# A change to a kernel

A Trainium2 kernel in raw Bass. Each change is traced through the code before it is run; then its result is given, and at the end why.

## The inputs

From the reference program:

~~~python
kernel_name = 'mk_xattn_ffn_d1_seqx_r8_776fa1'
_drawn_inputs = setup_inputs
def setup_inputs(seed: int=0):
    np.random.seed(seed)
    _w = jnp.asarray
    def _rec_inputs():
        import jax
        import jax.numpy as jnp
        _rk = jax.random.key(seed)
        x = 7.22e-05 + 1 * jax.random.normal(jax.random.fold_in(_rk, 1), (16, 128, 256), jnp.float32)
        _lenS = 128 - jax.random.randint(jax.random.fold_in(_rk, 7), (16,), 0, max(1, 128 // 4) + 1, jnp.int32)
        _lenS2 = 128 - jax.random.randint(jax.random.fold_in(_rk, 8), (16,), 0, max(1, 128 // 4) + 1, jnp.int32)
        _ctx_512P = jax.random.normal(jax.random.fold_in(_rk, 11), (16, 16, 64), jnp.float32)
        _ctx_512c = jax.random.dirichlet(jax.random.fold_in(_rk, 511), 0.3 * jnp.ones((16,), jnp.float32), (16, 128))
        _ctx_512t = jnp.einsum('bsk,bkd->bsd', _ctx_512c, _ctx_512P)
        _ctx_512t = _ctx_512t * jax.lax.rsqrt(jnp.mean(jnp.square(_ctx_512t)) + 1e-12) * 0.953939
        ctx_512 = -0.000514642 + 1.00011 * (_ctx_512t + 0.3 * jax.random.normal(jax.random.fold_in(_rk, 611), (16, 128, 64), jnp.float32))
        return (x, ctx_512)
    x, ctx_512 = _rec_inputs()
    def _L0_xattn_setup():
        import jax, jax.numpy as jnp
        import numpy as np
        import math
        NUM_Q_HEADS = 32
        NUM_KV_HEADS = 8
        key = jax.random.key(seed)
        k1, k2, k3 = jax.random.split(key, 3)
        B, S, E = (2, 256, 256)
        kv_E = NUM_KV_HEADS * (E // NUM_Q_HEADS)
        q = jax.random.normal(k1, (B, S, E), dtype=jnp.float32)
        k = jax.random.normal(k2, (B, S, kv_E), dtype=jnp.float32)
        v = jax.random.normal(k3, (B, S, kv_E), dtype=jnp.float32)
        return {'q': q, 'k': k, 'v': v}
    _L0_xattn_all = _L0_xattn_setup()
    _L0_xattn_in = {k: v for k, v in _L0_xattn_all.items() if k in ()}
    del _L0_xattn_all
    def _L0_ffn_setup():
        import jax, jax.numpy as jnp
        import numpy as np
        NUM_ACT = 2
        key = jax.random.key(seed)
        k1, k2, k3, k4, k5 = jax.random.split(key, 5)
        B, S, D, I, E = (4, 64, 256, 512, 8)
        x = jax.random.normal(k1, (B, S, D), dtype=jnp.float32)
        gate_w = jax.random.normal(k2, (E, D), dtype=jnp.float32) * 0.02
        w1 = jax.random.normal(k3, (E, I, D), dtype=jnp.float32) * 0.02
        w2 = jax.random.normal(k4, (E, D, I), dtype=jnp.float32) * 0.02
        w3 = jax.random.normal(k5, (E, I, D), dtype=jnp.float32) * 0.02
        return {'x': x, 'gate_w': gate_w, 'w1': w1, 'w2': w2, 'w3': w3}
    _L0_ffn_all = _L0_ffn_setup()
    _L0_ffn_in = {k: v for k, v in _L0_ffn_all.items() if k in ('gate_w', 'w1', 'w2', 'w3')}
    del _L0_ffn_all
    return {'x': x, 'ctx_512': ctx_512, 'L0_ffn_gate_w': _L0_ffn_in['gate_w'], 'L0_ffn_w1': _L0_ffn_in['w1'], 'L0_ffn_w2': _L0_ffn_in['w2'], 'L0_ffn_w3': _L0_ffn_in['w3']}
def setup_inputs(seed=0):
    import zlib
    import numpy as np
    out = dict(_drawn_inputs(seed))
    spreads = {}
    factors = {'L0_ffn_gate_w': 5.254, 'L0_ffn_w1': 4.615, 'L0_ffn_w2': 4.568, 'L0_ffn_w3': 4.567}
    for name, (base, spread) in spreads.items():
        noise = np.random.default_rng([zlib.crc32(name.encode()), seed]).standard_normal(out[name].shape)
        drawn = base * np.exp(spread * noise) if base else spread * noise
        out[name] = jnp.asarray(drawn.astype(out[name].dtype))
    for name, factor in factors.items():
        out[name] = (out[name] * factor).astype(out[name].dtype)
    return out
~~~

## The kernel

This version passes the check below. Parts that the changes do not touch are left out, as marked.

~~~python
from contextlib import ExitStack
import concourse.bass as bass
from concourse import mybir
from concourse.bass import IndirectOffsetOnAxis
ALU = mybir.AluOpType
ACT = mybir.ActivationFunctionType
AX = mybir.AxisListType
F32 = mybir.dt.float32
BF16 = mybir.dt.bfloat16
F32R = mybir.dt.float32r
I32 = mybir.dt.int32
U32 = mybir.dt.uint32
P = 128
B, D, KV, G, HD = 16, 256, 8, 4, 8
H = KV * G
T = B * P
E, F, TOPK = 8, 512, 2
KC, FC = D // P, F // P
EPS = 1e-5
SCALE = 1.0 / float(HD) ** 0.5
TERMS = [(0, 0), (0, 1), (0, 2), (1, 0), (1, 1), (2, 0)]
QK_ROWS = len(TERMS) * HD
QKM_ROWS = QK_ROWS + 3
VW = HD + 1
OT = KV * VW
REGION = T + P
RW = D + 2
NT = (TOPK * T + E * (P - 1)) // P
C_ID, C_TRI, C_ONE, C_IOTA, C_BASE, C_TILE, C_END = 0, 128, 256, 384, 392, 400, 400 + NT
def constants():
    import numpy as np
    c = np.zeros((P, C_END), np.float32)
    p = np.arange(P)
    c[:, C_ID:C_ID + P] = np.eye(P)
    c[:, C_TRI:C_TRI + P] = p[:, None] < p[None, :]
    c[:, C_ONE:C_ONE + P] = 1.0
    c[:, C_IOTA:C_IOTA + E] = np.arange(E)
    c[:, C_BASE:C_BASE + E] = np.arange(E) * REGION
    c[:, C_TILE:C_TILE + NT] = np.arange(NT)
    i = (np.arange(B + 1)[None, :] * P + p[:, None]).astype(np.int32)
    return c, i
def build(nc, x, kT, v, gateT, w1T, w3T, w2T, cf, ci, out):
    kparts_d = nc.dram_tensor("kparts_d", (3, P, KV * P), BF16, kind="Internal").ap()
    qparts_d = nc.dram_tensor("qparts_d", (B, 3, D, P), BF16, kind="Internal").ap()
    slots_d = nc.dram_tensor("slots_d", (E * REGION + P, RW), F32, kind="Internal").ap()
    with ExitStack() as ctx:
        attention = ExitStack()
        def sb(name, shape, dt=F32):
            return ctx.enter_context(nc.sbuf_tensor(name, shape, dt))
        def sb1(name, shape, dt=F32):
            return attention.enter_context(nc.sbuf_tensor(name, shape, dt))
        def sem(name):
            return ctx.enter_context(nc.semaphore(name))
        def sems(name, n):
            return [sem(f"{name}{i}") for i in range(n)]
# ... lines 56 to 102 left out
        xn2T = sb1("xn2T", [P, 2, KC, P])
        lg = sb1("lg", [P, E])
        top = sb1("top", [P, 8])
        topi = sb1("topi", [P, 8], U32)
# ... lines 107 to 125 left out
        bank = [ctx.enter_context(nc.psum_tensor(f"bank{i}", [P, 512], F32)) for i in range(8)]
        ps_s = bank[0:2]
        ps_e = bank[2:4]
        ps_o = bank[4:6]
        ps_a, ps_b = bank[6], bank[7]
        ps_h1, ps_h3 = bank[0:2], bank[2:4]
        ps_g, ps_y, ps_x = bank[4], bank[5], bank[6]
# ... lines 133 to 148 left out
        x2_ready, row_copied, tok_put = sem("x2_ready"), sem("row_copied"), sem("tok_put")
        xT2_ready, xT2_read, lg_ready, route = sem("xT2_ready"), sem("xT2_read"), sem("lg_ready"), sem("route")
        w_exp, w_step, hot_done = sem("w_exp"), sem("w_step"), sem("hot_done")
        seen_ready, rank_ready, pos_step = sem("seen_ready"), sem("rank_ready"), sem("pos_step")
# ... lines 153 to 158 left out
        LN, ROOT, ROUTE, POS, DST, TABLE = 5, 8, 6, 3, 1, 14
        W_PIECES = 8
        SPLIT = 512
        N_SPLIT = 2 * E * KC * F // SPLIT
        SPLITS = {i: [i - 1] for i in range(1, B - 2)}
        SPLITS.update({B - 2: [13, 20, 21, 22, 23], B - 1: [14, 24, 25, 26, 27],
                       B: [15, 16, 17, 18, 19, 28], B + 1: [29, 30, 31]})
        def split_column(m):
            return m // (N_SPLIT // 2), (m % (N_SPLIT // 2)) * SPLIT
        def tile_loop(engine, tile):
            for j in range(3):
                tile(j, j % 2)
            with engine.Fori(0, (NT - 5) // 2) as h:
                tile(h * 2 + 3, 1)
                tile(h * 2 + 4, 0)
            for j in range(NT - 2, NT):
                tile(j, j % 2)
        def known_below(j, n):
            return isinstance(j, int) and j < n
        def pair_count(j, u):
            return (j - u) * 8
        def pad_experts(engine, first):
            engine.wait_ge(table, DST)
            for e in range(first, E, 2):
                r = engine.value_load(dst[0:1, e:e + 1], min_val=e * REGION, max_val=e * REGION + T)
                engine.dma_start(slots_d[bass.ds(r, P), :], pad[:, :]).then_inc(pads_out, 16)
        block = ctx.enter_context(nc.Block())
        @block.sync
        def _(sp):
# ... lines 188 to 196 left out
            def stack_k():
                sp.wait_ge(kparts_out, 16)
                kd = kparts_d.rearrange("j (b d) n -> j d b n", d=HD)
                for i, (_, j) in enumerate(TERMS):
                    sp.dma_start(kst[i * HD:(i + 1) * HD, :, :], kd[j]).then_inc(kst_in, 16)
            def load_x(b):
                sp.wait_ge(ln1, LN * (b - 1))
                sp.dma_start(xin[:, b % 2, :], x[b * P:(b + 1) * P, :]).then_inc(in_x[b % 2], 16)
            def load_res(b):
                if b >= 2:
                    sp.wait_ge(x2_ready, b - 1)
                sp.dma_start(xres[:, b % 2, :], x[b * P:(b + 1) * P, :]).then_inc(in_res[b % 2], 16)
            def store_x2(b):
                sp.wait_ge(x2_ready, b + 1)
                sp.dma_start(out[b * P:(b + 1) * P, :], x2[:, b % 2, :]).then_inc(x2_out[b % 2], 16)
            def write_q(b):
                sp.wait_ge(q_res, 2 * b + 2)
                sp.dma_start(qparts_d[b].rearrange("j (c p) s -> p j c s", c=KC),
                             qp[:, b % 2].rearrange("p j (c s) -> p j c s", c=KC))\
                    .then_inc(qparts_out[b % 2], 16)
            def stack_q(b):
                sp.wait_ge(qparts_out[b % 2], 16 * (b // 2 + 1))
                if b >= 3:
                    sp.wait_ge(e_ready, 8 * (b - 2))
                if b == 0:
                    sp.wait_ge(kparts_out, 16)
                qd = qparts_d[b].rearrange("j (h d) s -> j d h s", d=HD)
                for i, (j, _) in enumerate(TERMS):
                    sp.dma_start(qst[i * HD:(i + 1) * HD, b % 3, :, :], qd[j]).then_inc(qst_in[b % 3], 16)
            def lay_neg(b):
                sp.wait_ge(negT_read, b + 1)
                if b >= 3:
                    sp.wait_ge(e_ready, 8 * (b - 2))
                sp.dma_start(qst[QK_ROWS:QKM_ROWS, b % 3, :, :],
                             negT[:, b % 2, :]).then_inc(neg_in[b % 3], 16)
            def load_w13(n):
                w, c = n // W_PIECES, n % W_PIECES * (E * KC * F // W_PIECES)
                if n >= 2:
                    sp.wait_ge(in_w13[n % 2], 16 * (n // 2))
                sp.dma_start(w13[:, w, c:c + E * KC * F // W_PIECES],
                             (w1T, w3T)[w][:, c:c + E * KC * F // W_PIECES]).then_inc(in_w13[n % 2], 16)
            def load_w2(n):
                c = n * (E * FC * D // W_PIECES)
                sp.dma_start(w2[:, c:c + E * FC * D // W_PIECES], w2T[:, c:c + E * FC * D // W_PIECES])\
                    .then_inc(in_w2, 16)
# ... lines 242 to 244 left out
            for i in range(-2, B + 1):
                if 0 <= i + 2 < B:
                    stack_q(i + 2)
                for b in range(2 if i == -2 else i + 5, min(i + 6, B)):
                    load_x(b)
                if 0 <= i < B:
# ... lines 251 to 265 left out
            def load_tile(j, u):
                r = sp.value_load(row0[0:1, bass.ds(j, 1)], min_val=0, max_val=E * REGION)
                if known_below(j, 1):
                    sp.wait_ge(pads_out, 16 * (E + 2))
                    for v_ in range(2):
                        sp.wait_ge(rows_out[v_], 16 * B)
                        sp.wait_ge(x2_out[v_], 16 * B // 2)
                if not known_below(j, 2):
                    sp.wait_ge(xT_ready, j - 1)
                    sp.wait_ge(meta_done, j - 1)
                sp.dma_start(xs[:, u, :], slots_d[bass.ds(r, P), :]).then_inc(xs_in[u], 16)
            tile_loop(sp, load_tile)
        @block.gpsimd
        def _(pool):
# ... lines 280 to 286 left out
            def put_v(b):
                if b == 0:
                    pool.wait_ge(in_v, 16)
                if b >= 2:
                    pool.wait_ge(pv_done, 8 * (b - 1))
                pool.tensor_copy(vb[:, b % 2, :, 0:HD], vnat[:, b]).then_inc(v_ready, 1)
            def add_res(b):
                pool.wait_ge(y_step, 2 * b + 2)
                pool.wait_ge(in_res[b % 2], 16 * (b // 2 + 1))
                if b >= 2:
                    pool.wait_ge(x2_out[b % 2], 16 * (b // 2))
                    pool.wait_ge(ln2, LN * (b - 1))
                pool.tensor_tensor(x2[:, b % 2, :], att[:, b % 2, :], xres[:, b % 2, :], ALU.add)\
                    .then_inc(x2_ready, 1)
            def put_token(b):
                if b >= 2:
                    pool.wait_ge(rows_out[b % 2], 32 * (b // 2))
                for k in range(TOPK):
                    pool.tensor_copy(rows[:, b % 2, k, D:D + 1].bitcast(I32), tok_id[:, b:b + 1])\
                        .then_inc(tok_put, 1)
            def add_seen(b):
                pool.wait_ge(route, ROUTE * b + 6)
                pool.wait_ge(seen_ready, b + 1)
                if b >= 1:
                    pool.wait_ge(rank_ready, b)
                pool.tensor_tensor(seen[:, (b + 1) % 2, :], seen[:, b % 2, :], hotb[:, b % 2, :], ALU.add)\
                    .then_inc(seen_ready, 1)
            def scatter(b):
                pool.wait_ge(pos_step, POS * b + 3)
                pool.wait_ge(row_copied, b + 1)
                pool.wait_ge(w_step, 3 * b + 3)
                pool.wait_ge(tok_put, 2 * b + 2)
                for k in range(TOPK):
                    pool.indirect_dma_start(
                        slots_d, IndirectOffsetOnAxis(ap=slot[:, b % 2, k:k + 1], axis=0),
                        rows[:, b % 2, k, :], None).then_inc(rows_out[b % 2], 16)
# ... lines 323 to 356 left out
            def add_out(j, u):
                pool.wait_ge(y2_read, j + 1)
                pool.wait_ge(meta_done, j + 1)
                pool.indirect_dma_start(
                    out, IndirectOffsetOnAxis(ap=meta[:, u, 0:1].bitcast(I32), axis=0),
                    ys[:, u, :], None, compute_op=ALU.add).then_inc(added[u], 16)
                pool.wait_ge(added[u], pair_count(j, u) + 16)
# ... lines 364 to 366 left out
        def _(pe):
            pe.wait_ge(in_id, 16)
            def q_transpose(b):
                pe.wait_ge(ln1, LN * b + LN)
                if b >= 6:
                    pe.wait_ge(pos_step, POS * (b - 6) + 1)
                elif b >= 3:
                    pe.wait_ge(negT_read, b - 2)
                elif b >= 1:
                    pe.wait_ge(q_res, 2 * b - 1)
                for c in range(KC):
                    m = pe.transpose(ps_a[:, c * P:(c + 1) * P], xn1[:, b % 2, c * P:(c + 1) * P], ident)
                m.then_inc(qT_ready, 1)
            def score_group(b, g):
                if g == 0:
                    pe.wait_ge(qst_in[b % 3], 16 * len(TERMS) * (b // 3 + 1))
                    if b == 0:
                        pe.wait_ge(kst_in, 16 * (len(TERMS) + 3))
                if 8 * b + g >= 2:
                    pe.wait_ge(max_done, 8 * b + g - 1)
                for h in range(G * g, G * g + G):
                    m = pe.matmul(ps_s[g % 2][:, (h % G) * P:(h % G + 1) * P], qst[0:QK_ROWS, b % 3, h, :],
                                  kst[0:QK_ROWS, b, g * P:(g + 1) * P], start=True, stop=True)
                m.then_inc(s_ready, 1)
            def neg_transpose(b):
                pe.wait_ge(neg_step, 4 * b + 4)
                if b == 0:
                    pe.wait_ge(const_b, 3)
                if b + 2 < B:
                    pe.wait_ge(q_res, 2 * (b + 2) + 1)
                else:
                    pe.wait_ge(pos_step, POS * (b - 4) + 1)
                pe.transpose(ps_a[0:3 * H, 0:P // 2].bitcast(BF16), negp[:, b % 2].rearrange("p j h -> p (j h)"),
                             identb[:, :]).then_inc(negT_ready, 1)
            def e_products(b, k):
                if k == 0:
                    pe.wait_ge(neg_in[b % 3], 16 * (b // 3 + 1))
                if 8 * b + k >= 2:
                    pe.wait_ge(exp_done, 8 * b + k - 1)
                pe.matmul(ps_e[k % 2][:, :], kst[0:QKM_ROWS, b, k * P:(k + 1) * P],
                          qst[0:QKM_ROWS, b % 3, k * G:(k + 1) * G, :].rearrange("p h s -> p (h s)"),
                          start=True, stop=True).then_inc(e_ready, 1)
            def pv(b, k):
                if k == 0:
                    pe.wait_ge(v_ready, b + 1)
                    if b >= 2:
                        pe.wait_ge(oT_read, b - 1)
                pe.wait_ge(exp_done, 8 * b + k + 1)
                pe.matmul(ps_o[b % 2][0:OT, :], vblk[:, b % 2, k * OT:(k + 1) * OT], prob[:, k % 4, :],
                          start=(k == 0), stop=(k == KV - 1)).then_inc(pv_done, 1)
            def y_transpose(b):
                pe.wait_ge(oT_read, b + 1)
                if b >= 1:
                    pe.wait_ge(route, ROUTE * (b - 1) + 1)
                for g in range(G):
                    m = pe.transpose(ps_b[:, g * OT:(g + 1) * OT], oT[:, b % 2, g * P:(g + 1) * P],
                                     ident[0:OT, 0:OT])
                m.then_inc(y_ready, 1)
            def x2_transpose(b):
                pe.wait_ge(ln2, LN * b + LN)
                pe.wait_ge(y_step, 2 * b + 2)
                for c in range(KC):
                    m = pe.transpose(ps_b[:, c * P:(c + 1) * P], rows[:, b % 2, 0, c * P:(c + 1) * P], ident)
                m.then_inc(xT2_ready, 1)
            def logits(b):
                pe.wait_ge(xT2_read, b + 1)
                if b == 0:
                    pe.wait_ge(in_small, 32)
                for c in range(KC):
                    m = pe.matmul(ps_b[:, 0:E], xn2T[:, b % 2, c, :], gate[:, c, :],
                                  start=(c == 0), stop=(c == KC - 1))
                m.then_inc(lg_ready, 1)
            def ranks(b):
                pe.wait_ge(route, ROUTE * b + 6)
                pe.wait_ge(seen_ready, b + 1)
                if b + 3 < B:
                    pe.wait_ge(negT_read, b + 4)
                else:
                    pe.wait_ge(pos_step, POS * (b - 1) + 1)
                pe.matmul(ps_a[:, 0:E], trib[:, :], hotb[:, b % 2, :], start=True, stop=False)
                pe.matmul(ps_a[:, 0:E], onesb[:, :], seen[:, b % 2, :], start=False, stop=True)\
                    .then_inc(rank_ready, 1)
            for i in range(-3, B + 2):
                for k in range(KV):
                    if 0 <= i < B:
                        e_products(i, k)
                    if k == 0 and 0 <= i - 1 < B:
                        pv(i - 1, KV - 1)
                    if k == 1 and 0 <= i + 3 < B:
                        q_transpose(i + 3)
                    if k == 1 and 0 <= i - 2 < B:
                        x2_transpose(i - 2)
                    if k == 2 and 0 <= i - 2 < B:
                        logits(i - 2)
                    if k == 3 and 0 <= i - 1 < B:
                        y_transpose(i - 1)
                    if k < 4 and 0 <= i + 1 < B:
                        score_group(i + 1, k + 4)
                    if k >= 4 and 0 <= i + 2 < B:
                        score_group(i + 2, k - 4)
                    if k == 5 and 0 <= i + 1 < B:
                        neg_transpose(i + 1)
                    if k == 6 and 0 <= i - 2 < B:
                        ranks(i - 2)
                    if k >= 1 and 0 <= i < B:
                        pv(i, k - 1)
            pe.matmul(ps_b[:, 0:E], onesb[:, :], seen[:, (B - 1) % 2, :], start=True, stop=False)
            pe.matmul(ps_b[:, 0:E], onesb[:, :], hotb[:, (B - 1) % 2, :], start=False, stop=True)\
                .then_inc(cnt_ready, 1)
            pe.wait_ge(table, TABLE)
            pe.wait_ge(in_w2, 16 * W_PIECES)
            pe.wait_ge(lo_done, N_SPLIT)
            def tile_transpose(j, u):
                pe.wait_ge(xs_in[u], pair_count(j, u) + 16)
                if not known_below(j, 1):
                    pe.wait_ge(xhi_done, j)
                    pe.wait_ge(xlo_done, j)
                for c in range(KC):
                    m = pe.transpose(ps_x[:, c * P:(c + 1) * P], xs[:, u, c * P:(c + 1) * P], ident)
                m.then_inc(xT_ready, 1)
            def tile_h(j, u, w, e, bank_, done, used):
                pe.wait_ge(xhi_done, j + 1)
                if not known_below(j, 2):
                    pe.wait_ge(used, j - 1)
                for x_, w_ in ((xhi, whi), (xhi, wlo), (xlo, whi)):
                    if x_ is xlo:
                        pe.wait_ge(xlo_done, j + 1)
                    for c in range(KC):
                        m = pe.matmul(bank_[u][:, :], x_[:, u, c * P:(c + 1) * P],
                                      w_[:, w, bass.ds(e * (KC * F) + c * F, F)],
                                      start=(w_ is whi and x_ is xhi and c == 0), stop=(x_ is xlo and c == KC - 1))
                m.then_inc(done, 1)
            def g_transpose(j, u):
                pe.wait_ge(g_done, j + 1)
                if not known_below(j, 1):
                    pe.wait_ge(gT_read, j)
                for c in range(FC):
                    m = pe.transpose(ps_g[:, c * P:(c + 1) * P], gat[:, u, c * P:(c + 1) * P], ident)
                m.then_inc(gT_ready, 1)
            def tile_y(j, u, e):
                pe.wait_ge(gT_read, j + 1)
                if not known_below(j, 1):
                    pe.wait_ge(y2_read, j)
                for c in range(FC):
                    m = pe.matmul(ps_y[:, 0:D], gT[:, c, :], w2[:, bass.ds(e * (FC * D) + c * D, D)],
                                  start=(c == 0), stop=(c == FC - 1))
                m.then_inc(y2_ready, 1)
            def expert(j):
                return pe.value_load(texp[0:1, bass.ds(j, 1)], min_val=0, max_val=E - 1)
            def tile(j, u):
                e = expert(j)
                tile_h(j, u, 0, e, ps_h1, h1_ready, sil_done)
                if not known_below(j, 1):
                    g_transpose(j - 1, 1 - u)
                tile_h(j, u, 1, e, ps_h3, h3_ready, g_done)
                if not (isinstance(j, int) and j == NT - 1):
                    tile_transpose(j + 1, 1 - u)
                if not known_below(j, 1):
                    tile_y(j - 1, 1 - u, expert(j - 1))
            tile_transpose(0, 0)
            tile_loop(pe, tile)
            g_transpose(NT - 1, (NT - 1) % 2)
            tile_y(NT - 1, (NT - 1) % 2, expert(NT - 1))
        @block.scalar
        def _(act):
            act.dma_start(kin, kT).then_inc(in_k, 16)
            act.dma_start(cst[:, :], cf).then_inc(in_id, 16)
            act.wait_ge(in_k, 16)
            act.activation(kp[:, 0, :], kin, ACT.Copy).then_inc(k_split, 1)
            act.wait_ge(k_split, 2)
            act.activation(kp[:, 1, :], kres, ACT.Copy).then_inc(k_split, 1)
            def exps(b, k):
                n = 8 * b + k
                act.wait_ge(e_ready, n + 1)
                if n >= 4:
                    act.wait_ge(pv_done, n - 3)
                act.activation(prob[:, k % 4, :], ps_e[k % 2][:, :], ACT.Exp, scale=SCALE).then_inc(exp_done, 1)
            def q_part1(b):
                act.wait_ge(qT_ready, b + 1)
                if b >= 2:
                    act.wait_ge(qparts_out[b % 2], 16 * (b // 2))
                act.activation(qp[:, b % 2, 0, :], ps_a[:, 0:D], ACT.Copy).then_inc(q_part, 1)
            def q_part2(b):
                act.wait_ge(q_res, 2 * b + 1)
                act.activation(qp[:, b % 2, 1, :], qres[:, b % 2, :], ACT.Copy).then_inc(q_part, 1)
            def copy_oT(b):
                act.wait_ge(pv_done, 8 * b + 8)
                if b >= 2:
                    act.wait_ge(y_ready, b - 1)
                act.activation(oT[:, b % 2, :], ps_o[b % 2][0:OT, :], ACT.Copy).then_inc(oT_read, 1)
            def copy_x2T(b):
                act.wait_ge(xT2_ready, b + 1)
                if b >= 2:
                    act.wait_ge(lg_ready, b - 1)
                act.activation(xn2T[:, b % 2].rearrange("p c s -> p (c s)"), ps_b[:, 0:D], ACT.Copy)\
                    .then_inc(xT2_read, 1)
            def copy_negT(b):
                act.wait_ge(negT_ready, b + 1)
                if b >= 2:
                    act.wait_ge(neg_in[(b - 2) % 3], 16 * ((b - 2) // 3 + 1))
                act.activation(negT[:, b % 2, :], ps_a[0:3 * H, 0:P // 2].bitcast(BF16), ACT.Copy)\
                    .then_inc(negT_read, 1)
            def copy_row(b):
                act.wait_ge(ln2, LN * b + LN)
                act.activation(rows[:, b % 2, 1, 0:D], rows[:, b % 2, 0, 0:D], ACT.Copy).then_inc(row_copied, 1)
            def split_hi(m):
                w, c = split_column(m)
                piece, r = m // 2, (m % 16) // 4
                act.wait_ge(in_w13[piece % 2], 16 * (piece // 2 + 1))
                if w == 0:
                    act.wait_ge(e_ready, 8 * (m + 1))
                elif r < 3:
                    act.wait_ge(e_ready, 8 * (max(b for b in range(B) if b % 3 == r) + 1))
                else:
                    act.wait_ge(pv_done, 8 * B)
                act.activation(whi[:, w, c:c + SPLIT], w13[:, w, c:c + SPLIT], ACT.Copy).then_inc(hi_done, 1)
            def weight_exp(b):
                act.wait_ge(route, ROUTE * b + 3)
                if b >= 1:
                    act.wait_ge(w_step, 3 * b)
                act.activation(dlt[:, 1:2], dlt[:, 0:1], ACT.Exp).then_inc(w_exp, 1)
            for i in range(-3, B + 2):
                todo = list(SPLITS.get(i, []))
                for k in range(KV):
                    if 0 <= i < B:
                        exps(i, k)
                    if todo and (k in (3, 4, 7) or i == B + 1) and not (i == B and k == 3):
                        for _ in range(len(todo) if k == 7 or i == B + 1 else 2):
                            if todo:
                                split_hi(todo.pop(0))
                    if k == 0 and 0 <= i - 1 < B:
                        copy_oT(i - 1)
                    if k == 1 and 0 <= i + 3 < B:
                        q_part1(i + 3)
                    if k == 1 and 0 <= i - 2 < B:
                        copy_x2T(i - 2)
                    if k == 2 and 0 <= i - 2 < B:
                        copy_row(i - 2)
                    if k == 3 and 0 <= i + 3 < B:
                        q_part2(i + 3)
                    if k == 5 and 0 <= i + 1 < B:
                        copy_negT(i + 1)
                    if k == 6 and 0 <= i - 2 < B:
                        weight_exp(i - 2)
            def copy_xhi(j, u):
                act.wait_ge(xT_ready, j + 1)
                if not known_below(j, 2):
                    act.wait_ge(h3_ready, j - 1)
                act.activation(xhi[:, u, :], ps_x[:, 0:D], ACT.Copy).then_inc(xhi_done, 1)
            def silu(j, u):
                act.wait_ge(h1_ready, j + 1)
                if not known_below(j, 1):
                    act.wait_ge(g_done, j)
                act.activation(sil, ps_h1[u][:, :], ACT.Silu).then_inc(sil_done, 1)
            def copy_gT(j):
                act.wait_ge(gT_ready, j + 1)
                if not known_below(j, 1):
                    act.wait_ge(y2_ready, j)
                act.activation(gT.rearrange("p c s -> p (c s)"), ps_g[:, :], ACT.Copy).then_inc(gT_read, 1)
            def tile(j, u):
                silu(j, u)
                if not known_below(j, 1):
                    copy_gT(j - 1)
                if not (isinstance(j, int) and j == NT - 1):
                    copy_xhi(j + 1, 1 - u)
            pad_experts(act, 1)
            act.wait_ge(table, TABLE)
            copy_xhi(0, 0)
            tile_loop(act, tile)
            copy_gT(NT - 1)
            act.wait_ge(added[0], 16 * ((NT + 1) // 2))
            act.wait_ge(added[1], 16 * (NT // 2))
        @block.vector
        def _(dve):
            def statistics(src, n, b, done):
                dve.bn_stats(stat[:, n, 0:6], src).then_inc(done, 1)
                dve.wait_ge(done, LN * b + 1)
                dve.bn_aggr(mv[:, n, :], stat[:, n, 0:6]).then_inc(done, 1)
                dve.wait_ge(done, LN * b + 2)
                dve.tensor_scalar(rs[:, n, 0:1], mv[:, n, 1:2], EPS, None, ALU.add).then_inc(done, 1)
                dve.wait_ge(done, LN * b + 3)
                dve.tensor_scalar(rs[:, n, 1:2].bitcast(I32), rs[:, n, 0:1].bitcast(I32), -0.5, float(0x5F3759DF),
                                  ALU.mult, ALU.add).then_inc(done, 1)
            def statistics1(b):
                dve.wait_ge(in_x[b % 2], 16 * (b // 2 + 1))
                statistics(xin[:, b % 2, :], 0, b, ln1)
            def apply1(b):
                dve.wait_ge(root1, ROOT * (b + 1))
                if b >= 2:
                    dve.wait_ge(qT_ready, b - 1)
                dve.tensor_scalar(xn1[:, b % 2, :], xin[:, b % 2, :], mv[:, 0, 0:1], rs[:, 0, 1:2],
                                  ALU.subtract, ALU.mult).then_inc(ln1, 1)
            def statistics2(b):
                dve.wait_ge(x2_ready, b + 1)
                statistics(x2[:, b % 2, :], 1, b, ln2)
            def apply2(b):
                dve.wait_ge(root2, ROOT * (b + 1))
                if b >= 2:
                    dve.wait_ge(rows_out[b % 2], 32 * (b // 2))
                    dve.wait_ge(xT2_ready, b - 1)
                dve.tensor_scalar(rows[:, b % 2, 0, 0:D], x2[:, b % 2, :], mv[:, 1, 0:1], rs[:, 1, 1:2],
                                  ALU.subtract, ALU.mult).then_inc(ln2, 1)
            def q_residual1(b):
                dve.wait_ge(q_part, 2 * b + 1)
                dve.tensor_tensor(qres[:, b % 2, :], ps_a[:, 0:D], qp[:, b % 2, 0, :], ALU.subtract)\
                    .then_inc(q_res, 1)
            def q_residual2(b):
                dve.wait_ge(q_part, 2 * b + 2)
                dve.tensor_tensor(qp[:, b % 2, 2, :], qres[:, b % 2, :], qp[:, b % 2, 1, :], ALU.subtract)\
                    .then_inc(q_res, 1)
            def maxima(b, g):
                dve.wait_ge(s_ready, 8 * b + g + 1)
                dve.tensor_reduce(negm[:, b % 2, g * G:(g + 1) * G],
                                  ps_s[g % 2][:, :].rearrange("p (h t) -> p h t", h=G), AX.X, ALU.max,
                                  negate=True).then_inc(max_done, 1)
            def split_neg(b):
                dve.wait_ge(max_done, 8 * b + 8)
                if b >= 2:
                    dve.wait_ge(negT_ready, b - 1)
                m, r, q = negm[:, b % 2, :], negr[:, b % 2, :], negp[:, b % 2]
                dve.tensor_copy(q[:, 0, :], m).then_inc(neg_step, 1)
                dve.wait_ge(neg_step, 4 * b + 1)
                dve.tensor_tensor(r, m, q[:, 0, :], ALU.subtract).then_inc(neg_step, 1)
                dve.wait_ge(neg_step, 4 * b + 2)
                dve.tensor_copy(q[:, 1, :], r).then_inc(neg_step, 1)
                dve.wait_ge(neg_step, 4 * b + 3)
                dve.tensor_tensor(q[:, 2, :], r, q[:, 1, :], ALU.subtract).then_inc(neg_step, 1)
            def normalise(b):
                dve.wait_ge(y_ready, b + 1)
                y = ps_b[:, 0:G * OT].rearrange("p (g k c) -> p g k c", g=G, k=KV)
                r = rden[:, :].rearrange("p (g k) -> p g k", g=G)
                dve.reciprocal(r, y[:, :, :, HD]).then_inc(y_step, 1)
                dve.wait_ge(y_step, 2 * b + 1)
                if b >= 2:
                    dve.wait_ge(x2_ready, b - 1)
                dve.tensor_tensor(att[:, b % 2, :].rearrange("p (k g d) -> p g k d", g=G, d=HD),
                                  y[:, :, :, 0:HD], r[:, :, :, None].broadcast_to((P, G, KV, HD)), ALU.mult)\
                    .then_inc(y_step, 1)
            def choose(b):
                dve.wait_ge(lg_ready, b + 1)
                n = ROUTE * b
                dve.tensor_copy(lg[:, :], ps_b[:, 0:E]).then_inc(route, 1)
                dve.wait_ge(route, n + 1)
                dve.max(top[:, :], lg[:, :]).then_inc(route, 1)
                dve.wait_ge(route, n + 2)
                if b >= 1:
                    dve.wait_ge(w_exp, b)
                dve.tensor_tensor(dlt[:, 0:1], top[:, 1:2], top[:, 0:1], ALU.subtract).then_inc(route, 1)
                dve.max_index(topi[:, :], top[:, :], lg[:, :]).then_inc(route, 1)
                dve.wait_ge(route, n + 4)
                dve.tensor_copy(topf[:, :], topi[:, 0:TOPK]).then_inc(route, 1)
                dve.wait_ge(route, n + 5)
                if b >= 2:
                    dve.wait_ge(seen_ready, b)
                    dve.wait_ge(rank_ready, b - 1)
                hk = hot[:, b % 2]
                dve.tensor_tensor(hk, cst[:, None, C_IOTA:C_IOTA + E].broadcast_to((P, TOPK, E)),
                                  topf[:, :, None].broadcast_to((P, TOPK, E)), ALU.is_equal).then_inc(hot_done, 1)
                dve.wait_ge(hot_done, b + 1)
                dve.tensor_tensor(hotb[:, b % 2, :], hk[:, 0, :], hk[:, 1, :], ALU.add).then_inc(route, 1)
            def split_lo(i, first, n):
                for at, m in list(enumerate(sum(SPLITS.values(), []))):
                    if m in SPLITS.get(i, [])[first:first + n]:
                        w, c = split_column(m)
                        dve.wait_ge(hi_done, at + 1)
                        dve.tensor_tensor(wlo[:, w, c:c + SPLIT], w13[:, w, c:c + SPLIT],
                                          whi[:, w, c:c + SPLIT], ALU.subtract).then_inc(lo_done, 1)
            def weigh(b):
                dve.wait_ge(w_exp, b + 1)
                if b >= 2:
                    dve.wait_ge(rows_out[b % 2], 32 * (b // 2))
                dve.tensor_scalar(dlt[:, 2:3], dlt[:, 1:2], 1.0, None, ALU.add).then_inc(w_step, 1)
                dve.wait_ge(w_step, 3 * b + 1)
                dve.reciprocal(rows[:, b % 2, 0, D + 1:D + 2], dlt[:, 2:3]).then_inc(w_step, 1)
                dve.wait_ge(w_step, 3 * b + 2)
                dve.tensor_tensor(rows[:, b % 2, 1, D + 1:D + 2], dlt[:, 1:2], rows[:, b % 2, 0, D + 1:D + 2],
                                  ALU.mult).then_inc(w_step, 1)
            def place(b):
                dve.wait_ge(rank_ready, b + 1)
                n = POS * b
                dve.tensor_tensor(pos[:, :], ps_a[:, 0:E], cst[:, C_BASE:C_BASE + E], ALU.add).then_inc(pos_step, 1)
                dve.wait_ge(pos_step, n + 1)
                dve.tensor_tensor(posk[:, :, :], hot[:, b % 2], pos[:, None, :].broadcast_to((P, TOPK, E)), ALU.mult)\
                    .then_inc(pos_step, 1)
                dve.wait_ge(pos_step, n + 2)
                if b >= 2:
                    dve.wait_ge(rows_out[b % 2], 32 * (b // 2))
                with nc.allow_low_precision(reason="slot numbers are whole and below 2**24"):
                    dve.tensor_reduce(slot[:, b % 2, :], posk[:, :, :], AX.X, ALU.add).then_inc(pos_step, 1)
            dve.memset(onesb[:, :], 1.0).then_inc(const_b, 1)
            statistics1(0)
            dve.wait_ge(k_split, 1)
            dve.tensor_tensor(kres, kin, kp[:, 0, :], ALU.subtract).then_inc(k_split, 1)
            apply1(0)
            dve.wait_ge(k_split, 3)
            dve.tensor_tensor(kp[:, 2, :], kres, kp[:, 1, :], ALU.subtract).then_inc(k_split, 1)
            dve.wait_ge(in_id, 16)
            dve.tensor_copy(identb[:, :], ident).then_inc(const_b, 1)
            dve.tensor_copy(trib[:, :], cst[:, C_TRI:C_TRI + P]).then_inc(const_b, 1)
            for i in range(-3, B + 3):
                if 0 <= i + 1 < B:
                    maxima(i + 1, 4)
                if 0 <= i + 4 < B:
                    statistics1(i + 4)
                if 0 <= i + 1 < B:
                    maxima(i + 1, 5)
                if 0 <= i + 3 < B:
                    q_residual1(i + 3)
                if 0 <= i + 1 < B:
                    maxima(i + 1, 6)
                if i >= B - 2:
                    split_lo(i, 0, 2 if i <= B else 9)
                if 0 <= i - 2 < B:
                    choose(i - 2)
                if 0 <= i + 1 < B:
                    maxima(i + 1, 7)
                    split_neg(i + 1)
                if 0 <= i - 1 < B:
                    normalise(i - 1)
                split_lo(i, 0 if i < B - 2 else 2, 1 if i <= B else 0)
                if 0 <= i + 2 < B:
                    maxima(i + 2, 0)
                if 0 <= i + 3 < B:
                    q_residual2(i + 3)
                if 0 <= i - 1 < B:
                    statistics2(i - 1)
                if 0 <= i + 2 < B:
                    maxima(i + 2, 1)
                if 0 <= i + 4 < B:
                    apply1(i + 4)
                if 0 <= i + 2 < B:
                    maxima(i + 2, 2)
                if B - 2 <= i <= B:
                    split_lo(i, 3, 9)
                if 0 <= i - 2 < B:
                    weigh(i - 2)
                if 0 <= i + 2 < B:
                    maxima(i + 2, 3)
                if 0 <= i - 2 < B:
                    place(i - 2)
                if 0 <= i - 1 < B:
                    apply2(i - 1)
            step = [0]
            def link(ins):
                step[0] += 1
                ins.then_inc(table, 1)
                dve.wait_ge(table, step[0])
            dve.wait_ge(cnt_ready, 1)
            bc = (P, NT, E)
            link(dve.tensor_tensor(dst[:, :], ps_b[:, 0:E], cst[:, C_BASE:C_BASE + E], ALU.add))
            link(dve.tensor_scalar(cnti[:, 0, :], ps_b[:, 0:E], float(P - 1), None, ALU.add))
            link(dve.tensor_scalar(cnti[:, 1, :], cnti[:, 0, :], 7, None, ALU.arith_shift_right))
            link(dve.tensor_copy(ntl[:, :], cnti[:, 1, :]))
            link(dve.tensor_tensor_scan(cum[:, :], cst[:, C_ONE:C_ONE + E], ntl[:, :], 0.0, ALU.mult, ALU.add))
            tiles = cst[:, C_TILE:C_TILE + NT]
            link(dve.tensor_tensor(ge[:, :, :], tiles[:, :, None].broadcast_to(bc),
                                   cum[:, None, :].broadcast_to(bc), ALU.is_ge))
            link(dve.tensor_tensor(gn[:, :, :], ge[:, :, :], ntl[:, None, :].broadcast_to(bc), ALU.mult))
            link(dve.tensor_reduce(te[:, :], ge[:, :, :], AX.X, ALU.add))
            link(dve.tensor_reduce(tx[:, :], gn[:, :, :], AX.X, ALU.add))
            link(dve.tensor_tensor(tx[:, :], tiles, tx[:, :], ALU.subtract))
            link(dve.tensor_scalar(ta[:, :], te[:, :], float(REGION), None, ALU.mult))
            link(dve.scalar_tensor_tensor(ta[:, :], tx[:, :], float(P), ta[:, :], ALU.mult, ALU.add))
            link(dve.tensor_scalar(row0[:, :], ta[:, :], float(E * REGION), None, ALU.min))
            link(dve.tensor_scalar(texp[:, :], te[:, :], float(E - 1), None, ALU.min))
            def copy_meta(j, u):
                dve.wait_ge(xs_in[u], pair_count(j, u) + 16)
                if not known_below(j, 2):
                    dve.wait_ge(added[u], pair_count(j, u))
                dve.tensor_copy(meta[:, u, :], xs[:, u, D:D + 2]).then_inc(meta_done, 1)
            def gate_h(j, u):
                dve.wait_ge(sil_done, j + 1)
                dve.wait_ge(h3_ready, j + 1)
                if not known_below(j, 2):
                    dve.wait_ge(gT_ready, j - 1)
                dve.tensor_tensor(gat[:, u, :], ps_h3[u][:, :], sil, ALU.mult).then_inc(g_done, 1)
            def scale_y(j, u):
                dve.wait_ge(y2_ready, j + 1)
                dve.wait_ge(meta_done, j + 1)
                if not known_below(j, 2):
                    dve.wait_ge(added[u], pair_count(j, u))
                dve.tensor_scalar(ys[:, u, :], ps_y[:, 0:D], meta[:, u, 1:2], None, ALU.mult).then_inc(y2_read, 1)
            def copy_xlo(j, u):
                dve.wait_ge(xhi_done, j + 1)
                if not known_below(j, 2):
                    dve.wait_ge(h3_ready, j - 1)
                dve.tensor_tensor(xlo[:, u, :], ps_x[:, 0:D], xhi[:, u, :], ALU.subtract).then_inc(xlo_done, 1)
            def tile(j, u):
                copy_meta(j, u)
                if not known_below(j, 1):
                    scale_y(j - 1, 1 - u)
                gate_h(j, u)
                if not (isinstance(j, int) and j == NT - 1):
                    copy_xlo(j + 1, 1 - u)
            copy_xlo(0, 0)
            tile_loop(dve, tile)
            scale_y(NT - 1, (NT - 1) % 2)
def kernel(x, ctx_512, L0_ffn_gate_w, L0_ffn_w1, L0_ffn_w2, L0_ffn_w3):
    import numpy as np
    import concourse.bacc as bacc
    from concourse.bass_utils import run_bass_kernel_spmd
    x, c = np.asarray(x), np.asarray(ctx_512)
    gw, w1, w2, w3 = (np.asarray(a) for a in (L0_ffn_gate_w, L0_ffn_w1, L0_ffn_w2, L0_ffn_w3))
    def up(w):
        return w.reshape(E, F, KC, P).transpose(3, 0, 2, 1).reshape(P, E * KC * F)
    cf, ci = constants()
    arrays = {
        "x": x.reshape(T, D),
        "kT": c.reshape(B, P, KV, HD).transpose(0, 3, 2, 1).reshape(P, KV * P),
        "v": c.reshape(T, KV * HD),
        "gateT": gw.reshape(E, KC, P).transpose(2, 1, 0),
        "w1T": up(w1),
        "w3T": up(w3),
        "w2T": w2.reshape(E, D, FC, P).transpose(3, 0, 2, 1).reshape(P, E * FC * D),
        "cf": cf,
        "ci": ci,
    }
    arrays = {f"in_{n}": np.ascontiguousarray(a) for n, a in arrays.items()}
    nc = bacc.Bacc("TRN2", target_bir_lowering=False, num_devices=1)
    args = [nc.dram_tensor(n, a.shape, mybir.dt.from_np(a.dtype), kind="ExternalInput").ap()
            for n, a in arrays.items()]
    out = nc.dram_tensor("out_rows", (T + P, D), F32, kind="ExternalOutput").ap()
    build(nc, *args, out)
    r = run_bass_kernel_spmd(nc, [arrays], core_ids=[0])
    return r.results[0]["out_rows"][:T].reshape(B, P, D)
~~~

## The check

Each version is built for the chip and then run in the instruction-level simulator with its race detector on. The run must end, and the outputs must be finite and agree with the reference within bounds. A version can fail by a data race, a semaphore race, a deadlock, NaN or inf, wrong values, a read of memory that it has not written, or a refusal by the build. The simulator fills memory that was never written with NaN and refuses most reads of bytes that still belong to an earlier tile. The race detector takes semaphore waits and drains, with what follows from them, as order. Queue order serves between TensorE's matmuls and transposes, except in the row-tile case below; on another engine it does not order a compute instruction's write after an earlier compute instruction's read, whatever the distance. It also counts as data races, when nothing orders them, two engines on one PSUM bank and 32-partition quadrant, reads included; two matmuls from different row tiles of one tiling mode into one bank and quadrant; and two Pool instructions in which different Q7 cores both read or both write the same 16 partitions, the cores being counted from each operand's start partition. A wait on an engine's compute instruction covers its earlier compute instructions. Most reads of SBUF or PSUM bytes last written under another tensor's name are refused, padding included.

## Change 1, to the kernel above

~~~diff
--- before.py
+++ after.py
@@ -590,8 +590,8 @@
                 for k in range(KV):
                     if 0 <= i < B:
                         exps(i, k)
-                    if todo and (k in (3, 4, 7) or i == B + 1) and not (i == B and k == 3):
-                        for _ in range(len(todo) if k == 7 or i == B + 1 else 2):
+                    if todo and k >= 3:
+                        for _ in range(2 if i == B else 1):
                             if todo:
                                 split_hi(todo.pop(0))
                     if k == 0 and 0 <= i - 1 < B:
@@ -702,10 +702,11 @@
                 dve.tensor_tensor(att[:, b % 2, :].rearrange("p (k g d) -> p g k d", g=G, d=HD),
                                   y[:, :, :, 0:HD], r[:, :, :, None].broadcast_to((P, G, KV, HD)), ALU.mult)\
                     .then_inc(y_step, 1)
+            def read_logits(b):
+                dve.wait_ge(lg_ready, b + 1)
+                dve.tensor_copy(lg[:, :], ps_b[:, 0:E]).then_inc(route, 1)
             def choose(b):
-                dve.wait_ge(lg_ready, b + 1)
                 n = ROUTE * b
-                dve.tensor_copy(lg[:, :], ps_b[:, 0:E]).then_inc(route, 1)
                 dve.wait_ge(route, n + 1)
                 dve.max(top[:, :], lg[:, :]).then_inc(route, 1)
                 dve.wait_ge(route, n + 2)
@@ -774,16 +775,17 @@
                     q_residual1(i + 3)
                 if 0 <= i + 1 < B:
                     maxima(i + 1, 6)
-                if i >= B - 2:
+                if i >= B:
                     split_lo(i, 0, 2 if i <= B else 9)
                 if 0 <= i - 2 < B:
-                    choose(i - 2)
+                    read_logits(i - 2)
                 if 0 <= i + 1 < B:
                     maxima(i + 1, 7)
                     split_neg(i + 1)
                 if 0 <= i - 1 < B:
                     normalise(i - 1)
-                split_lo(i, 0 if i < B - 2 else 2, 1 if i <= B else 0)
+                if 0 <= i - 2 < B:
+                    choose(i - 2)
                 if 0 <= i + 2 < B:
                     maxima(i + 2, 0)
                 if 0 <= i + 3 < B:
@@ -792,12 +794,13 @@
                     statistics2(i - 1)
                 if 0 <= i + 2 < B:
                     maxima(i + 2, 1)
+                split_lo(i, 0 if i < B else 2, 1 if i <= B else 0)
                 if 0 <= i + 4 < B:
                     apply1(i + 4)
                 if 0 <= i + 2 < B:
                     maxima(i + 2, 2)
                 if B - 2 <= i <= B:
-                    split_lo(i, 3, 9)
+                    split_lo(i, 1 if i < B else 3, 9)
                 if 0 <= i - 2 < B:
                     weigh(i - 2)
                 if 0 <= i + 2 < B:
@@ -853,11 +856,11 @@
                 dve.tensor_tensor(xlo[:, u, :], ps_x[:, 0:D], xhi[:, u, :], ALU.subtract).then_inc(xlo_done, 1)
             def tile(j, u):
                 copy_meta(j, u)
-                if not known_below(j, 1):
-                    scale_y(j - 1, 1 - u)
                 gate_h(j, u)
                 if not (isinstance(j, int) and j == NT - 1):
                     copy_xlo(j + 1, 1 - u)
+                if not known_below(j, 1):
+                    scale_y(j - 1, 1 - u)
             copy_xlo(0, 0)
             tile_loop(dve, tile)
             scale_y(NT - 1, (NT - 1) % 2)
~~~

### Trace

1. Hunks in order.
 - ACT loop: `split_hi` now runs at every `k >= 3`, one per k, two per k at i = B (16). It writes `whi`, reads `w13`, increments `hi_done`.
 - `choose` loses its first copy to `read_logits`: reads bank 7 (`ps_b`), writes `lg`, first `route` increment of a batch.
 - DVE loop: the early `split_lo` only from i = 16. `read_logits(i-2)` takes `choose`'s place, and `choose(i-2)` goes after `normalise(i-1)`.
 - DVE loop: the single `split_lo` moves after `maxima(i+2,1)`; the late one starts at 1 for i = 14, 15 and at 3 for i = 16.
 - Tile phase: `scale_y(j-1)` moves after `gate_h(j)` and `copy_xlo(j+1)`; it touches bank 5, `ys`, `meta`, `y2_read`.

2. Are all 32 pieces still split on ACT? i = 1..13 has one each, taken at k=3. i=14 has [13,20,21,22,23], taken at k=3..7. i=15 has [14,24..27], taken at k=3..7. i=16 has six, taken as (15,16), (17,18), (19,28) at k=3,4,5. i=17 has 29,30,31 at k=3,4,5. The sum is 13+5+5+6+3 = 32, in `SPLITS` order, so `at + 1` in `split_lo` still names the right `hi_done` count.

3. Do the pieces still wait for the memory they replace? The waits are inside `split_hi` and are untouched: m=20 waits `e_ready` 112, m=24 waits 120, m=16 waits 128, m=28 waits `pv_done` 128. Can m=28 at i=16, k=5 stall for ever? `pv(15,7)` is issued by PE at i=16, k=0 and needs `exp_done` 128, from ACT at i=15. It is met. The placement of `load_w13` on SP is in omitted lines; the printed `load_w13` waits only on `in_w13` itself. What SP waits for before it cannot be read there.

4. DVE side of the pieces. i <= 13: `split_lo(i,0,1)`. i=14,15: (0,1) then (1,9), all five. i=16: (0,2), (2,1), (3,9), all six. i=17: (0,9), then n=0. `lo_done` reaches 32 once each, matching `pe.wait_ge(lo_done, N_SPLIT)`.

5. Could these waits cycle? At i=16 the early pair 15,16 needs ACT at k=3. ACT before that passes `copy_x2T(14)`, needing `ln2` 75 from `apply2(14)`, DVE i=15. No dependence on DVE i=16 exists. Pieces 18,19,28 come at k<=5, before `weight_exp(14)`, and `weigh(14)` follows them on DVE. At i=17, piece 29 follows `copy_x2T(15)`, which needs `apply2(15)` of DVE i=16; met.

6. At i=14, piece 23 is at ACT k=7, after `weight_exp(12)` and `exps(14,7)`. The latter needs PE past `ranks(12)`: `route` 78 from `choose(12)`, earlier in that DVE iteration; `negT_read` 16, from `copy_negT(15)` at k=5, which needs `split_neg(15)`, also earlier, and `pos_step` 34 from `place(11)`, i=13. `seen_ready` 13 needs `add_seen(11)`, fed by `choose(11)` and `rank_ready` 11. At i=15, `ranks(13)` needs `pos_step` 37, `place(12)`, i=14. No loop closes through the late `split_lo`.

7. `read_logits(b)` is guarded by `lg_ready >= b+1` and brings `route` to 6b+1. Is `lg` overwritten while still read? Its last reader is `max_index` of b-1; DVE passed `wait_ge(route, n + 4)` in `choose(b-1)`, and four increments need all four instructions. That closes the overwrite. The new read in `choose` starts behind `wait_ge(route, n + 1)`.

8. Bank 7: `y_transpose(i-1)` waits `route` 6(i-2)+1, exactly `read_logits(i-2)`. `normalise(i-1)` then waits `y_ready` i. Since the copy stays ahead of `normalise`, PE is not blocked. The next `x2_transpose(i-1)` waits `y_step` 2i. Had the whole of `choose` moved, `normalise` would have waited on itself; the split avoids that. At the end, `ranks(15)` waits `route` 96, so the count matmuls into bank 7 follow the last read.

9. Does the delayed `choose(i-2)` stall others? It now follows `maxima(i+1,7)`, needing `score_group(i+1,7)` at PE k=3, and `normalise(i-1)`, needing `copy_oT(i-1)` at ACT k=0 and `x2_ready` i-2 from `add_res(i-3)`. PE first needs the rest of the choice in `ranks(i-2)` at k=6, ACT in `weight_exp(i-2)` at k=6. PE's `score_group(i+2,2)` at k=6 needs `maxima(i+2,0)`, after `choose`; `choose` waits only for older work: `w_exp` b, `seen_ready` b, `rank_ready` b-1.

10. What order did the moved waits give to neighbours? `split_neg` has its own `negT_ready` wait. `att` has `x2_ready`. `rden` is rewritten by the next `reciprocal`, while its reader is the earlier multiply: `statistics2(b-1)` waits `x2_ready`, which `add_res` raises after `y_step`, so the read is finished. `hot` was read by `place(b-2)`, followed by `wait_ge(pos_step, n + 2)`. `hotb` readers are covered by `seen_ready` b and `rank_ready` b-1, still ahead of it. `q_residual2`, which now precedes the moved `split_lo`, waits `q_part` itself.

11. Tile phase, j=0: `copy_meta(0)`, `gate_h(0)`, `copy_xlo(1)`. j=1: the same for 1 and 2, then `scale_y(0,0)`. Can DVE block on `xhi_done` before `scale_y` frees bank 5? `copy_xlo(j+1)` needs `copy_xhi(j+1)`, behind `copy_gT(j-1)`, which needs `y2_ready` j-1, that is `tile_y(j-2)` in PE tile j-1. That needs `y2_read` j-2, given by `scale_y(j-3)` in DVE tile j-2. PE's `tile_transpose(j+1)` precedes `tile_y(j-1)`. Everything needed is older.

12. `meta`: `scale_y(j-1)` reads slot 1-u; its next writer `copy_meta(j+1)` is later and waits `added[1-u]` for tile j-1, whose add follows `y2_read` j. `ys` keeps its `added` wait: for j=3, `scale_y(2,0)` waits 16. In a middle trip, j=21, `scale_y(20,0)` waits `added[0]` 160, ten adds of tiles 0..18. Last trip j=38 runs `scale_y(37,1)`, then the tail runs `scale_y(38,0)`. `copy_meta(j)` needs tile j-2 added, and `scale_y(j-2)` ended DVE tile j-1; no self-wait. `xlo` keeps `h3_ready`, `gat` keeps `gT_ready`.

13. Weighing: no operand shape or memory changes, each piece is handled once, and every moved instruction carries its wait. The riskiest access is the `lg` copy from bank 7, now apart from `choose`; `pe.wait_ge(route, ROUTE * (b - 1) + 1)` and `wait_ge(route, n + 1)` close it. The remaining risk is the omitted SP and Pool loop order against the earlier `split_hi` at i=16. The forecast is a pass.

Verdict before the run: it passes the check (chance of passing: 90 in 100).

### Result

The version passed the check.

## Why change 1 passed

A near version deadlocked:

~~~text
DeadlockException: Deadlock detected!
simulate(): machine quiescent with 36 timeline(s) still parked — deadlock:
  core 0 I-1372: parked on SemWait { wait: SyncWait { sync_type: semaphore, id: 155, ant_name: Some("route"), wait_mode: sem_ge_imm, wait_value: Some(78), wait_reg: None }, receive_overhead_ns: 8 }
  core 0 I-3225: parked on SemWait { wait: SyncWait { sync_type: semaphore, id: 155, ant_name: Some("route"), wait_mode: sem_ge_imm, wait_value: Some(73), wait_reg: None }, receive_overhead_ns: 29 }
[cut]
~~~

From that version to this one:

~~~diff
--- before.py
+++ after.py
@@ -776,5 +776,5 @@
                 if 0 <= i + 1 < B:
                     maxima(i + 1, 6)
-                if i >= B - 2:
+                if i >= B:
                     split_lo(i, 0, 2 if i <= B else 9)
                 if 0 <= i - 2 < B:
@@ -795,5 +795,5 @@
                 if 0 <= i + 2 < B:
                     maxima(i + 2, 1)
-                split_lo(i, 0 if i < B - 2 else 2, 1 if i <= B else 0)
+                split_lo(i, 0 if i < B else 2, 1 if i <= B else 0)
                 if 0 <= i + 4 < B:
                     apply1(i + 4)
@@ -801,5 +801,5 @@
                     maxima(i + 2, 2)
                 if B - 2 <= i <= B:
-                    split_lo(i, 3, 9)
+                    split_lo(i, 1 if i < B else 3, 9)
                 if 0 <= i - 2 < B:
                     weigh(i - 2)
~~~

The easiest place to break was the DVE's wait for split pieces ahead of the logits copy. At i = 14 `SPLITS` gives [13, 20, 21, 22, 23], and ACT now issues piece 20 at k = 4, after `exps(14, 4)`.

The near version still ran `split_lo(i, 0, 2 if i <= B else 9)` under `if i >= B - 2:`, before `read_logits(12)`. Its second piece needs `hi_done` 15, so ACT must pass `exps(14, 4)`, which waits for `e_ready` 117. PE issues that `e_products` after `y_transpose(13)` at k = 3, which waits for `route` 6·12 + 1 = 73. Only `read_logits(12)`, behind the blocked DVE wait, gives it. The message shows a wait for 73, and one for 78, which is likely Pool's `add_seen(12)`; it does not name the engines.

`if i >= B:` keeps that early pair away from i = 14 and 15. At i = 16 there are no `exps`, and pieces 15 and 16 come at k = 3 behind work that needs nothing from that DVE trip.

The kernel before the change had the early pair too, but its ACT issued pieces 13 and 20 both at k = 3, after `exps(14, 3)`, whose product PE issues before `y_transpose(13)`.

The rule comes from the code: each queue runs in order, and a wait must not depend on an instruction behind it.

The trace in hindsight. The forecast was right. Step 6 decided it: it followed piece 23, the last of i = 14, through ACT k = 7 and PE's `ranks(12)` and found each need met earlier on the DVE. Step 8 supplied the other half, that `y_transpose` waits on the `route` increment of `read_logits`, which stays ahead. Step 6 did not spell out `route` 73 for piece 20, the link on which the near version stopped. Step 13 ranked the `lg` copy as riskiest; the near run points at the split waits instead. Steps 3 and 13 left the order of `load_w13` on SP open because those lines are not printed; the pass settles that doubt for the simulator. The near version's order on a chip is not run.

To carry over. When pieces of work are spread later over one engine's queue, check each consumer wait placed before an increment that releases a third engine, and trace whether the producer now sits behind that engine's blocked instruction.
